# A change to a kernel

A Trainium2 kernel in raw Bass. Each change is traced through the code before it is run; then its result is given, and at the end why.

## The inputs

From the reference program:

~~~python
kernel_name = 'mk_decoder_postln_d4_seqx_r4_2deed3'
~~~

The reference program's inputs, by name, type and shape:

~~~text
x: float32 [4, 1024, 256]
ctx_1024: float32 [4, 77, 256]
fside_BxS2_0: float32 [4, 77]
L0_attn_W_qkv: float32 [768, 256]
L0_attn_b_qkv: float32 [768]
L0_attn_W_proj: float32 [256, 256]
L0_attn_b_proj: float32 [256]
L0_attn_s_act_qkv: float32 []
L0_attn_zp_act_qkv: float32 []
L0_attn_s_w_qkv: float32 [768]
L0_attn_zp_w_qkv: float32 [768]
L0_attn_s_attn: float32 []
L0_attn_zp_attn: float32 []
L0_attn_s_act_proj: float32 []
L0_attn_zp_act_proj: float32 []
L0_attn_s_w_proj: float32 [256]
L0_attn_zp_w_proj: float32 [256]
L0_xattn_Wq: float32 [256, 256]
L0_xattn_Wk: float32 [256, 256]
L0_xattn_Wv: float32 [256, 256]
L0_xattn_Wo: float32 [256, 256]
L0_ffn_wg: float32 [256, 8]
L0_ffn_w_gate: float32 [8, 256, 1024]
L0_ffn_w_down: float32 [8, 1024, 256]
L1_attn_Wq: float32 [256, 256]
L1_attn_bq: float32 [256]
L1_attn_Wk: float32 [256, 256]
L1_attn_bk: float32 [256]
L1_attn_Wv: float32 [256, 256]
L1_attn_bv: float32 [256]
L1_attn_q_scale: float32 [16]
L1_attn_q_bias: float32 [16]
L1_attn_k_scale: float32 [16]
L1_attn_k_bias: float32 [16]
L1_attn_v_scale: float32 [16]
L1_attn_v_bias: float32 [16]
L1_attn_Wo: float32 [256, 256]
L1_attn_bo: float32 [256]
L1_ffn_wqkv: float32 [2, 256, 1536]
L1_ffn_q_scale: float32 [2, 64]
L1_ffn_k_scale: float32 [2, 64]
L1_ffn_wo: float32 [2, 512, 256]
L1_ffn_ln_g: float32 [2, 256]
L1_ffn_ln_b: float32 [2, 256]
L1_ffn_w1: float32 [2, 256, 1364]
L1_ffn_b1: float32 [2, 1364]
L1_ffn_w2: float32 [2, 682, 256]
L1_ffn_b2: float32 [2, 256]
L2_attn_norm_w: float32 [256]
L2_attn_in_proj_w: float32 [1024, 256]
L2_attn_conv_w: float32 [512, 1, 4]
L2_attn_conv_b: float32 [512]
L2_attn_x_proj_w: float32 [96, 512]
L2_attn_dt_proj_w: float32 [512, 64]
L2_attn_dt_proj_b: float32 [512]
L2_attn_A_log: float32 [512, 16]
L2_attn_D: float32 [512]
L2_attn_out_proj_w: float32 [256, 512]
L2_xattn_W: float32 [256, 512]
L2_xattn_b: float32 [256]
L2_ffn_W_fc: float32 [1024, 256]
L2_ffn_W_proj: float32 [256, 1024]
L3_attn_Wq: float32 [256, 256]
L3_attn_bq: float32 [256]
L3_attn_Wk: float32 [256, 64]
L3_attn_bk: float32 [64]
L3_attn_Wv: float32 [256, 64]
L3_attn_bv: float32 [64]
L3_attn_Wc: float32 [64, 64]
L3_attn_We: float32 [64, 64]
L3_attn_Wo: float32 [256, 256]
L3_attn_bo: float32 [256]
L3_attn_gamma: float32 [256]
L3_attn_beta: float32 [256]
L3_xattn_Wq: float32 [256, 256]
L3_xattn_Wkv: float32 [256, 512]
L3_xattn_Wout: float32 [256, 256]
L3_xattn_bout: float32 [256]
L3_ffn_w_queries: float32 [256, 256]
L3_ffn_keys: float32 [4, 128, 2, 32]
L3_ffn_down_embed: float32 [4096, 256]
L3_ffn_up_embed: float32 [4096, 256]
L3_ffn_w_gate: float32 [512, 256]
L3_ffn_w_up: float32 [512, 256]
L3_ffn_w_down: float32 [256, 512]
~~~

## The kernel

This version passes the check below. Parts that the changes do not touch are left out, as marked.

~~~python
from contextlib import ExitStack, contextmanager
import concourse.bass as bass
from concourse import mybir
F32 = mybir.dt.float32
BF16 = mybir.dt.bfloat16
U32 = mybir.dt.uint32
U8 = mybir.dt.uint8
ALU = mybir.AluOpType
ACT = mybir.ActivationFunctionType
AX = mybir.AxisListType
P = 128
BATCH, SEQ, DIM = 4, 1024, 256
TOKENS = BATCH * SEQ
CTX = 77
FC = DIM // P
GROUP = 512
GROUPS = TOKENS // GROUP
HEADS, HEAD = 16, 16
SLOT = 32
PACK = P // SLOT
HGS = HEADS // PACK
PADDED = HEADS * SLOT
TILES = SEQ // P
# ... lines 24 to 26 left out
C_ID, C_MEAN, C_ONES, C_HEADMEAN, C_DEN, C_FART, C_FARN, C_KEEPT, C_BEFORE = (P * n for n in range(9))
# ... lines 28 to 51 left out
    def then(instruction):
        count[0] += 1
        instruction.then_inc(sem, 1)
        eng.wait_ge(sem, count[0])
# ... lines 56 to 66 left out
        self.xt = ctx.enter_context(sbuf(nc, "residual", [P, FC, TOKENS], F32))
        self.const = ctx.enter_context(sbuf(nc, "constants", [P, C_END], F32))
        self.id_bf, self.far_t, self.far_n = (ctx.enter_context(sbuf(nc, n, [P, P], BF16)) for n in ("identity_bf16", "far_t_bf16", "far_n_bf16"))
        self.eps = ctx.enter_context(sbuf(nc, "epsilons", [P, 4], F32))
        self.z = ctx.enter_context(sbuf(nc, "norm_sum", [P, 2, FC, GROUP], F32))
        self.sq = ctx.enter_context(sbuf(nc, "norm_squares", [P, 2, FC, GROUP], F32))
        self.root = ctx.enter_context(sbuf(nc, "norm_root", [P, 2, GROUP // P], F32))
    def keep_semaphore(self, name):
        return self.ctx.enter_context(self.nc.semaphore(name))
    def c(self, start, n=P):
        return self.const[:, start:start + n]
def add_norm(chip, toks, psum, product=None, ready=None, bias=None, affine=None, keeps=1.0, beside=None, zero_mean=False):
    nc, z, sq, root = chip.nc, chip.z, chip.sq, chip.root
# ... lines 80 to 167 left out
def centre_products(chip, weights, biases=()):
# ... lines 169 to 195 left out
def fake_quant(nc, then, tmp, level, src, scalars, out):
    inv, zero, scale = (scalars[:, n:n + 1] for n in range(3))
    then(nc.vector.tensor_scalar(tmp, src, inv, zero, ALU.mult, ALU.add))
    then(nc.vector.tensor_scalar(level, tmp, 0.0, QMAX, ALU.max, ALU.min))
    return nc.vector.tensor_scalar(out, level, zero, scale, ALU.subtract, ALU.mult)
PARTS = 3
PAIRS = [(0, 0), (0, 1), (0, 2), (1, 0), (1, 1), (2, 0)]
STACK = len(PAIRS) * HEAD
HALF_HEADS = P // HEAD
HALVES = SEQ // GROUP
PER_HALF = GROUP // P
# ... lines 207 to 213 left out
def split_attention(chip, mode, params, key_bias=None, norm=None, quant=None):
    nc, io = chip.nc, chip.io
    w, wo, b_qk, v_bias, bo = params
    quantised, normed, causal, cross = (mode == m for m in ("quant", "normed", "causal", "cross"))
    own, context, maxed = not cross, cross or causal, not quantised
# ... lines 219 to 225 left out
    def items(half):
        out = [(None, 0)] if context else []
        if own:
            tiles = PER_HALF * (half + 1) if causal else TILES
            out += [(kt, max(0, kt - PER_HALF * half) * P if causal else 0) for kt in range(tiles)]
        return out
    slots = [(g, half, kt, off) for g in range(HGS) for half in range(HALVES) for kt, off in items(half)]
    last_slot = {(g, half): n for n, (g, half, _, _) in enumerate(slots)}
    diagonal = lambda half, kt: causal and kt is not None and kt >= PER_HALF * half
    def first_pass(g):
        out = []
        for qt in range(TILES):
            if context:
                out.append((qt, None, None))
# ... lines 240 to 249 stand in the diff
        out += [("vproj", m, nx, j) for j in range(HALVES)] if own else []
        if normed:
            out += [("vars", m, nx, t) for t in range(sides)]
            out += [(kind, m, nx) for kind in ("vsquares", "vsum", "roots", "inverse", "wide")]
            for t in range(sides):
                out += [("spread", m, nx, t, j) for j in range(HALVES)] + [("split", m, nx, t)]
            out.append(("vaffine", m, nx))
# ... lines 257 to 262 stand in the diff
        for n, (g, half, kt, off) in enumerate(slots):
            s = n % per_group
            if s == 0:
                ahead = prepare(1, 0) if g == 0 else prepare(0, 1) if has_next and g == HGS // 2 else []
            target, nx = ((g + 1) % HGS, (g + 1) // HGS)
            jobs = first_pass(target) if maxed and (not nx or has_next) else []
            spread = max(1, per_group - 3)
            share = jobs[len(jobs) * s // spread:len(jobs) * (s + 1) // spread] if s < spread else []
            take = lambda: [ahead.pop(0) for _ in range(min(at_once, len(ahead))) if s or cross]
            order += due.pop(n, [])
            order.append(("scores", n, 0))
            while turned:
                order.append(("scaled",) + turned.pop(0))
            cuts = [len(share) // 5, 3 * len(share) // 5]
            order += take() + maxima(target, nx, share[:cuts[0]])
            order.append(("scores", n, 1))
            order += maxima(target, nx, share[cuts[0]:cuts[1]])
            if n:
                order.append(("values", n - 1))
                if last_slot[slots[n - 1][:2]] == n - 1:
                    order.append(("raw",) + slots[n - 1][:2])
                    due.setdefault(n + sums_after, []).append(("sums",) + slots[n - 1][:2])
                    done = slots[n - 1][:2]
                    due.setdefault(n + normal_after - (1 if own else 0), []).append(("den_wide",) + done)
                    due.setdefault(n + normal_after, []).append(("normal",) + done)
                    if not quantised:
                        due[n + normal_after].append(("scaled",) + done)
            order += take() + maxima(target, nx, share[cuts[1]:])
            late = [s_ for s_ in due.get(n + 1, []) if s_[0] == "normal"] if quantised else []
            for s_ in late:
                due[n + 1].remove(s_)
                order.append(s_)
                turned.append(s_[1:])
            if jobs and s == min(spread, per_group - 1):
                order.append(("turn", target, nx))
        for n in sorted(due):
            order += due[n]
            if quantised:
                order += [("scaled",) + s_[1:] for s_ in due[n] if s_[0] == "normal"]
        last = slots[-1][:2]
        return order + [("values", len(slots) - 1)] + [(kind,) + last for kind in ("raw", "sums", "den_wide", "normal", "scaled")]
    first_order = prepare(0, 1) + (maxima(0, 1, first_pass(0)) + [("turn", 0, 1)] if maxed else [])
    with ExitStack() as ctx:
        sb = lambda name, shape, dt=F32: ctx.enter_context(sbuf(nc, name, shape, dt))
# ... lines 307 to 318 stand in the diff
        wide_inverse = sb("wide_inverse", [P, raws, PER_HALF * PACK, SLOT])
        stage = chip.z
        room = chip.sq[:, :, :, :].rearrange("p n c t -> p n (c t)")
        features = sb("features", [P, sides, SEQ])[:, :, :] if normed else room
        squares = wide_root = room
        scratch = [nc.dram_tensor(f"{mode}_parts_{t}", (PARTS, DIM, SEQ), BF16).ap() for t in range(2)]
        if own:
# ... lines 326 to 342 left out
        with step(nc, "set set_by_pool dve_step") as (block, set_, set_by_pool, dve_step):
# ... lines 344 to 355 left out
            def _(dve):
# ... lines 357 to 361 left out
                if quantised:
                    then = in_order(dve, dve_step)
                    zero, zero_bf, row = inverse[:, 0, 0:1], parts[:, 0, 0:1], inverse[:, 0, 1:2]
                    then(nc.vector.tensor_copy(zero, quant[:, 2:3]))
                    then(nc.vector.memset(row, 0.0))
                    for p in range(PARTS):
                        then(nc.vector.tensor_copy(zero_bf, zero))
                        then(nc.vector.tensor_tensor(zero, zero, zero_bf, ALU.subtract))
                        then(nc.vector.scalar_tensor_tensor(out=row, in0=zero_bf, scalar=chip.c(C_PARTROW + p, 1), in1=row,
                                                            op0=ALU.mult, op1=ALU.add))
# ... lines 372 to 378 stand in the diff
            ring = {step_: r for r, step_ in enumerate(s for s in order if s[0] in ring_kinds)}
            turns = place
            prepared = [(s[1], s[2]) for s in order if s[0] == "project" and s[3:] == (0, 0)]
            batch_of = lambda nx: b_next if nx else b
            quick = b is None or cross
            raw_index = lambda step_: HALVES * step_[1] + step_[2]
            heads_of = lambda m: slice(m * HALF_HEADS, (m + 1) * HALF_HEADS)
# ... lines 386 to 397 stand in the diff
                    _, m, nx, t = step_
                    count = sides * k_of(step_) + t
                    if normed:
                        eng.wait_ge(affine_ready, HALVES * (count + 1))
                    else:
                        eng.wait_ge(ring_read, ring[("project", m, nx, t, HALVES - 1)] + 1)
# ... lines 404 to 409 left out
                    ops.tensor_tensor(parts[:, 2, :], own_f, parts[:, 1, :], ALU.subtract).then_inc(parts_ready, 1)
                def stage_free(eng, step_):
                    if k_of(step_):
                        eng.wait_ge(ring_ready, last_read[k_of(step_) - 1] + 1)
                @block.tensor
                def _(pe):
                    def ring_bank(step_):
                        r = ring[step_]
                        if r >= 2:
                            pe.wait_ge(ring_read, r - 1)
                        return r_ps[:, r % 2, :]
                    def stacks_ready(g, nx):
                        m = g * PACK // HALF_HEADS
                        if (m, nx) in prepared:
                            pe.wait_ge(stacked[m], 16 * len(PAIRS) * sides)
                            if context:
                                k = prepared.index((m, nx)) + 1
                                pe.wait_ge(now_ready, (2 if cross else 1) * k)
                                if not cross:
                                    pe.wait_ge(keys_loaded, 16 * len(PAIRS) * k)
                    for step_ in order:
                        kind = step_[0]
# ... lines 432 to 438 stand in the diff
                        elif kind == "vproj":
                            _, m, nx, j = step_
                            out = ring_bank(step_)
                            for i in range(PER_HALF):
                                for c in range(FC):
                                    last = nc.tensor.matmul(out[:, i * P:(i + 1) * P], x(c, j)[:, i * P:(i + 1) * P], w[:, 2, c, m * P:(m + 1) * P],
                                                            start=(c == 0), stop=(c == FC - 1))
                            last.then_inc(ring_ready, 1)
                        elif kind == "vars":
                            _, m, nx, t = step_
                            out = ring_bank(step_)
                            pe.wait_ge(squares_ready, place[("squares", m, nx, t)] + 1)
# ... lines 451 to 506 left out
                        elif kind == "values":
# ... lines 508 to 512 left out
                            if own and n == old_slots:
                                pe.wait_ge(ring_read, ring[("vproj", 1, 0, HALVES - 1)] + 1)
                                if normed:
                                    pe.wait_ge(v_done, place[("vaffine", 1, 0)] + 1)
                            if first and g:
                                pe.wait_ge(raw_ready, HALVES * (g - 1) + half + 1)
                            for i in range(PACK):
                                h = PACK * g + i
                                vals = values_now[:, h, :] if kt is None else v[:, kt, h, :]
                                last = nc.tensor.matmul(o_ps[SLOT * i:SLOT * (i + 1), half, off:GROUP], vals,
                                                        probs[0:k_rows, n % 2, i // 2, i % 2, off:GROUP], start=first, stop=final)
                            last.then_inc(outputs_added, 1)
                        elif kind == "sums":
                            _, g, half = step_
                            out = ring_bank(step_)
                            pe.wait_ge(raw_ready, HALVES * g + half + 1)
                            for t in range(PER_HALF):
# ... lines 530 to 535 stand in the diff
                            pe.wait_ge(wide_ready, HALVES * g + half + 1)
                            for t in range(PER_HALF):
                                spread = wide_inverse[:, half % raws, t * PACK:(t + 1) * PACK, :].rearrange("p h r -> p (h r)")
                                last = nc.tensor.transpose(out[:, t * P:(t + 1) * P], spread, chip.c(C_ID))
                            last.then_inc(ring_ready, 1)
                @block.scalar
                def _(act):
# ... lines 543 to 552 stand in the diff
                            if k_of(step_):
                                before = prepared[k_of(step_) - 1]
                                act.wait_ge(ring_ready, ring[("spread",) + before + (sides - 1, HALVES - 1)] + 1)
                            nc.scalar.activation(squares[:, t, :], features[:, t, :], ACT.Square).then_inc(squares_ready, 1)
                        elif kind == "vsquares":
                            _, m, nx = step_
                            act.wait_ge(ring_read, ring[("vproj", m, nx, HALVES - 1)] + 1)
                            act.wait_ge(ring_ready, ring[("vars", m, nx, 0)] + 1)
                            nc.scalar.activation(squares[:, 0, :].rearrange("p (t h d) -> p t h d", t=TILES, d=HEAD), v[:, :, heads_of(m), 0:HEAD],
                                                 ACT.Square).then_inc(v_squares, 1)
                        elif kind == "roots":
                            _, m, nx = step_
                            act.wait_ge(ring_read, ring[("vars", m, nx, sides - 1)] + 1)
                            act.wait_ge(v_summed, k_of(step_) + 1)
                            nc.scalar.activation(head_root[:, :, :, :], head_root[:, :, :, :], ACT.Sqrt, bias=chip.eps[:, 1:2]).then_inc(roots_ready, 1)
# ... lines 568 to 576 left out
                        elif kind == "scores":
# ... lines 578 to 581 left out
                            if n >= 2:
                                act.wait_ge(outputs_added, n - 1)
                            dst = probs[0:k_rows, n % 2, pair, :, off:GROUP]
                            if quantised:
                                act.wait_ge(scores_read, e + 1)
                                nc.scalar.activation(dst, levels[:, e % 2, :, :], ACT.Exp, bias=quant[:, 4:5], scale=scale).then_inc(probs_ready, 1)
                            else:
                                act.wait_ge(scores_ready, e + 1)
                                nc.scalar.activation(dst, s_ps[0:k_rows, 2 * (e % 2):2 * (e % 2) + 2, off:GROUP], ACT.Exp,
                                                     scale=scale).then_inc(probs_ready, 1)
                        elif kind == "raw":
                            _, g, half = step_
                            act.wait_ge(outputs_added, last_slot[(g, half)] + 1)
                            before = raw_index(step_) - raws
# ... lines 596 to 601 stand in the diff
                            nc.scalar.activation(wide_inverse[:, half % raws, :, :], inverse[:, half % raws, :].rearrange("p (n o) -> p n o", o=1)
                                                 .to_broadcast((P, PER_HALF * PACK, SLOT)), ACT.Copy).then_inc(wide_ready, 1)
                @block.vector
                def _(dve):
                    then = in_order(dve, dve_step)
                    tt, ts, copy = nc.vector.tensor_tensor, nc.vector.tensor_scalar, nc.vector.tensor_copy
                    for step_ in order:
                        kind = step_[0]
                        held = ("normal",) + step_[1:] if kind == "scaled" else step_
                        if held in ring and kind != "normal":
                            r = ring[held]
                            src = r_ps[:, r % 2, :]
# ... lines 614 to 623 stand in the diff
                                dve.wait_ge(parts_ready, sides * k_of(step_))
                            factor = quant[:, 1:2] if quantised and t == 0 else 1.0
                            ts(features[:, t, j * GROUP:(j + 1) * GROUP], src, factor, b_qk[:, t, m:m + 1], ALU.mult, ALU.add).then_inc(ring_read, 1)
                        elif kind == "split" and quick:
                            split(dve, nc.vector, then, step_)
                        elif kind == "vproj":
                            _, m, nx, j = step_
                            if nx and b is not None:
                                dve.wait_ge(outputs_added, old_slots)
                            out = v[:, j * PER_HALF:(j + 1) * PER_HALF, heads_of(m), 0:HEAD]
                            rows_ = src.rearrange("p (t h d) -> p t h d", t=PER_HALF, d=HEAD)
                            if v_bias is None:
                                copy(out, rows_).then_inc(ring_read, 1)
                            else:
                                bias = v_bias[:, m * P:(m + 1) * P].rearrange("p (o h d) -> p o h d", o=1, d=HEAD).to_broadcast((P, PER_HALF, HALF_HEADS, HEAD))
# ... lines 639 to 660 left out
                        elif kind == "max":
# ... lines 662 to 665 left out
                            else:
                                cols = min(GROUP, (qt + 1) * P - j * GROUP) if causal else GROUP
                                at = j + kinds - HALVES
                                nc.vector.reduce_max(row_max[:, i, qt, at:at + 1], src[:, 0:cols], AX.X).then_inc(ring_read, 1)
                        elif kind == "turn":
# ... lines 671 to 680 left out
                            dve.wait_ge(ring_ready, r + 1)
                            if turns[step_]:
                                dve.wait_ge(top_written, 16 * turns[step_])
                            copy(top_rows[:, :], src[0:PARTS * PACK * TILES, 0:P]).then_inc(ring_read, 1)
                        elif kind == "scores" and quantised:
                            _, n, pair = step_
                            e = 2 * n + pair
                            dve.wait_ge(scores_ready, e + 1)
# ... lines 689 to 694 stand in the diff
                        elif kind == "scaled":
                            _, g, half = step_
                            out = ot[:, place[step_] % 2, :]
                            if place[step_] >= 2:
                                dve.wait_ge(heads_joined[place[step_] % 2], 16 * PACK * (place[step_] // 2))
                            tt(out, raw_out[:, half % raws, :], src, ALU.mult).then_inc(ring_read, 1)
                            if quantised:
                                dve.wait_ge(ring_read, r + 1)
                                fake_quant(nc, then, out, byte_room[:, 0:GROUP], out, quant[:, 5:8], out).then_inc(scaled_ready, 1)
                @block.gpsimd
                def _(pool):
                    then = in_order(pool, pool_step)
                    tt, copy = nc.gpsimd.tensor_tensor, nc.gpsimd.tensor_copy
                    for step_ in order:
# ... lines 709 to 720 left out
                        elif kind == "vaffine":
# ... lines 722 to 724 left out
                            wide = lambda n: norm[1][:, n, :].rearrange("p (o u d) -> p o u d", o=1, u=1).to_broadcast((P, TILES, HALF_HEADS, HEAD))
# ... lines 726 to 728 left out
                def _(sp):
                    for step_ in order:
# ... lines 731 to 745 left out
                        elif kind == "turn":
                            g = step_[1]
                            sp.wait_ge(ring_read, ring[step_] + 1)
                            sp.dma_start(top_dram.rearrange("p i (q n) -> (p i q) n", n=P), top_rows[:, :]).then_inc(top_written, 16)
                            sp.wait_ge(top_written, 16 * (turns[step_] + 1))
                            sp.dma_start(q_stack[max_row:rows, PACK * g:PACK * (g + 1), :], top_dram).then_inc(top_loaded, 16)
                        elif kind == "scaled":
                            _, g, half = step_
                            if quantised:
# ... lines 755 to 760 stand in the diff
                                             ot[SLOT * i:SLOT * i + HEAD, place[step_] % 2, :]).then_inc(heads_joined[place[step_] % 2], 16)
                    for m, nx in prepared:
                        sp.wait_ge(stacked[m], 16 * len(PAIRS) * sides)
                    if context and not cross:
                        sp.wait_ge(keys_loaded, 16 * len(PAIRS) * len(prepared))
                    joins = sum(1 for s in order if s[0] == "scaled")
                    for now_joined in heads_joined if joins else ():
                        sp.wait_ge(now_joined, 16 * PACK * joins // 2)
# ... lines 769 to 786 stand in the diff
    width = BATCH * CTX
    with banks(nc, "context_psum", [P, 2 + BATCH, GROUP], F32) as ps, step(
            nc, "projected features_ready parts_ready bias_parts written bias_written stacked values_ready dve_step") as (
            block, projected, features_ready, parts_ready, bias_parts, written, bias_written, stacked, values_ready, dve_step):
        bias_at = 2 * width
# ... lines 792 to 811 left out
        def _(dve):
            then = in_order(dve, dve_step)
            jobs = []
# ... lines 815 to 829 left out
        def _(sp):
            if key_bias is not None:
                sp.wait_ge(bias_parts, 1)
                at = nc.dram_tensor(f"{mode}_bias_parts", (PARTS, width), BF16).ap()
# ... lines 834 to 848 left out
def load_split(chip, ctx, layer, v_bias=True):
    nc, io = chip.nc, chip.io
    sb = lambda name, shape: ctx.enter_context(sbuf(nc, name, shape, F32))
    w = sb("split_w", [P, 3, FC, DIM])
    wo = sb("split_wo", [P, FC, DIM])
    b_qk = sb("split_b", [P, 2, FC])
    bo = sb("split_bo", [P, FC])
# ... lines 856 to 861 left out
def quantised_attention(chip):
    nc, io = chip.nc, chip.io
    with ExitStack() as ctx:
        sb = lambda name, shape: ctx.enter_context(sbuf(nc, name, shape, F32))
        params = load_split(chip, ctx, "L0_attn")
        w, wo, b_qk, _, _ = params
        ten = sb("scalars", [P, 8])
        quant = sb("quant", [P, 11])
        quant_x = quant[:, 8:11]
        with ExitStack() as early:
# ... lines 872 to 880 left out
            with step(nc, "dve_step") as (block, dve_step):
                @block.vector
                def _(dve):
# ... lines 884 to 898 left out
                    jobs = [(w[:, t, c, :], inv[:, t, :], sw[:, 1, t, :], sw[:, 0, t, :]) for t in range(3) for c in range(FC)]
# ... lines 900 to 917 left out
def normed_attention(chip):
    nc, io = chip.nc, chip.io
    with ExitStack() as ctx:
        sb = lambda name, shape: ctx.enter_context(sbuf(nc, name, shape, F32))
        params = load_split(chip, ctx, "L1_attn")
        w, _, b_qk, v_bias, _ = params
# ... lines 924 to 927 left out
        with banks(nc, "bias_means", [P, 2 * FC], F32) as mean_ps, step(nc, "means_ready dve_step") as (block, means_ready, dve_step):
# ... lines 929 to 933 left out
            def _(dve):
                then = in_order(dve, dve_step)
                heads = [w[:, :, :, :].rearrange("p t c (h d) -> p (t c h) d", d=HEAD), v_bias[:, :].rearrange("p (h d) -> p h d", d=HEAD)]
                at = 0
# ... lines 938 to 954 left out
KV_HEADS = 4
REPEAT = HEADS // KV_HEADS
def linear_attention(chip):
    nc, io = chip.nc, chip.io
    with ExitStack() as ctx:
        sb = lambda name, shape: ctx.enter_context(sbuf(nc, name, shape, F32))
# ... lines 961 to 963 left out
        wo, bo = sb("linear_wo", [P, REPEAT, DIM]), sb("linear_bo", [P, FC])
# ... lines 965 to 986 left out
def linear_features(chip, b, wq, bq, wkv, bkv, wc, wk, wkv_up, q_f, k_f, k_rows, v_rows):
    nc = chip.nc
    part = lambda j: slice(j * GROUP, (j + 1) * GROUP)
# ... lines 990 to 993 left out
    jobs = queries[:4] + keys + rows + queries[4:]
# ... lines 995 to 1068 left out
def linear_chunks(chip, q_f, k_f, k_rows, v_rows, ot):
    nc = chip.nc
    with ExitStack() as ctx:
        sb = lambda name, shape: ctx.enter_context(sbuf(nc, name, shape, F32))
        masked = sb("masked_products", [P, 2, KV_HEADS, GROUP])
        state = sb("linear_state", [P, 2, P])
        raw = sb("linear_raw", [P, 2, GROUP])
        inverse, wide = sb("linear_inverse", [P, 2, KV_HEADS * REPEAT]), sb("linear_inverse_wide", [P, 2, KV_HEADS * REPEAT, SLOT])
# ... lines 1077 to 1081 left out
        own = lambda g: slice(SLOT * g, SLOT * g + HEAD)
        with step(nc, "products_ready masked_ready state_summed state_ready out_ready raw_ready sums_ready inverse_ready wide_ready spread_ready out_done dve_step") as (
# ... lines 1084 to 1086 left out
            def _(pe):
# ... lines 1088 to 1110 left out
                def sums(c):
# ... lines 1112 to 1118 left out
                def spread(c):
# ... lines 1120 to 1183 left out
def context_mlp(chip):
    nc, io = chip.nc, chip.io
    with ExitStack() as ctx:
        rows = ctx.enter_context(sbuf(nc, "context_rows", [CTX, BATCH, DIM], F32))
        stage = ctx.enter_context(sbuf(nc, "context_stage", [P, FC, CTX], F32))
# ... lines 1189 to 1216 left out
def concat_context(chip):
    nc, io = chip.nc, chip.io
    with ExitStack() as ctx:
        sb = lambda name, shape: ctx.enter_context(sbuf(nc, name, shape, F32))
        w = sb("concat_w", [P, 2 * FC, DIM])
        bias = sb("concat_b", [P, FC])
        sums = sb("context_sums", [P, FC, BATCH])
# ... lines 1224 to 1251 left out
def spiking_ffn(chip):
# ... lines 1253 to 1255 left out
    steps, beta, threshold = 5, 0.9, 1.0
    with ExitStack() as ctx:
        sb = lambda name, shape: ctx.enter_context(sbuf(nc, name, shape, F32))
        w1, w2 = sb("fc_w", [P, FC, inner]), sb("proj_w", [P, ic, DIM])
        h = sb("hidden", [P, ic, GROUP])
        y, mem, spike, total = (sb(n, [P, FC, GROUP]) for n in ("drive", "membrane", "spike", "spikes"))
# ... lines 1262 to 1312 left out
EXPERTS, EXPERT_INNER = 8, 1024
CAPACITY = 2 * TOKENS // EXPERTS
TOKEN_TILES = TOKENS // P
ROUND_EXPERTS = 4
def token_rows(chip, rows, logits=None, gate_w=None):
    nc = chip.nc
    per = GROUP // P
    with ExitStack() as ctx:
        stage = ctx.enter_context(sbuf(nc, "token_stage", [P, FC, GROUP], F32))
# ... lines 1322 to 1347 left out
def route(chip, logits, place, scatter_to, gates):
    nc = chip.nc
    E, N = EXPERTS, TOKEN_TILES
    with ExitStack() as ctx:
        sb = lambda name, shape: ctx.enter_context(sbuf(nc, name, shape, F32))
# ... lines 1353 to 1357 left out
        total = sb("tile_totals", [P, 2, 2, N, E])
        slot = sb("slots", [P, 2, N])
# ... lines 1360 to 1363 left out
        wide = lambda t: t.rearrange("p (n o) -> p n o", o=1).to_broadcast((P, N, E))
# ... lines 1365 to 1433 left out
    slots = EXPERTS * CAPACITY
# ... lines 1435 to 1438 left out
        sb = lambda name, shape, dt=F32: ctx.enter_context(sbuf(nc, name, shape, dt))
        place, scatter_to = sb("place", [P, 2, TOKEN_TILES], U32), sb("scatter_to", [P, 2, TOKEN_TILES], U32)
# ... lines 1441 to 1565 left out
    sb = lambda name, shape, dt=F32: ctx.enter_context(sbuf(nc, name, shape, dt))
    gathered = [chip.keep_semaphore(f"gathered_{t}") for t in range(tiles)]
    got = sb("got", [P, tiles, 2, DIM])
    at = sb("place_now", [P, tiles, 2], U32)
# ... lines 1570 to 1608 left out
WIDE_HEADS, WIDE = 8, 64
INNER = WIDE_HEADS * WIDE
# ... lines 1611 to 1616 left out
        sb = lambda name, shape: ctx.enter_context(sbuf(nc, name, shape, F32))
# ... lines 1618 to 1656 left out
    H2, HP, half, late = 2 * WIDE_HEADS, WIDE_HEADS // 2, WIDE // 2, 3
    oc = INNER // P
    with ExitStack() as ctx:
        sb = lambda name, shape, dt=F32: ctx.enter_context(sbuf(nc, name, shape, dt))
        wqkv = sb("wide_w", [P, FC, 3 * INNER])
        wo = sb("wide_wo", [P, oc, DIM])
# ... lines 1663 to 1668 left out
        root = sb("qk_root", [P, 2, H2])
        qk, qk_cos = (sb(n, [P, 2, H2, WIDE]) for n in ("qk", "qk_cos"))
        squares, qk_sin = (t[:, :, :, :].rearrange("p n c t -> p n (c t)").rearrange("p n (h d) -> p n h d", d=WIDE) for t in (chip.z, chip.sq))
        qk_t = sb("qk_t", [P, 4, 2, HP, P])
        values = sb("wide_values", [P, 4, INNER])
# ... lines 1674 to 1982 left out
        sb = lambda name, shape: ctx.enter_context(sbuf(nc, name, shape, F32))
# ... lines 1984 to 1989 left out
        h, sq, root = chip.z, chip.sq, chip.root
        gate = sb("gate", [P, 2, GROUP])
        hidden = sb("gated_hidden", [P, 2, HC, GROUP])
        after = sb("gated_after", [P, FC, TOKENS])
# ... lines 1994 to 2089 left out
STATES, TAPS, RANK = 16, 4, 64
SC = 2 * DIM // P
# ... lines 2092 to 2096 left out
        sb = lambda name, shape: ctx.enter_context(sbuf(nc, name, shape, F32))
# ... lines 2098 to 2199 left out
        sb = lambda name, shape: ctx.enter_context(sbuf(nc, name, shape, F32))
# ... lines 2201 to 2328 left out
        sb = lambda name, shape: ctx.enter_context(sbuf(nc, name, shape, F32))
        decay, state, term = (sb(n, [P, 2, SEQ]) for n in ("decay", "state", "term"))
        scaled = sb("added_rows", [P, 2, TILES, P])
# ... lines 2332 to 2334 left out
        total = STATES * SC
        half = lambda j: slice(j * GROUP, (j + 1) * GROUP)
# ... lines 2337 to 2415 left out
KEYS, TOP, SIDES, RHEADS, RDIM = 128, 8, 2, 4, 32
# ... lines 2417 to 2422 left out
        sb = lambda name, shape, dt=F32: ctx.enter_context(sbuf(nc, name, shape, dt))
# ... lines 2424 to 2433 left out
        b["stage"], b["q_t"] = sb("r_stage", [P, FC, GROUP]), sb("r_queries", [P, SIDES, GROUP])
# ... lines 2435 to 2437 left out
        b["sums"] = sb("r_sums", [P, RHEADS, TOP, TOP])
# ... lines 2439 to 2475 left out
    order = [("gate", 0, 0), ("hide", 0, 0)]
# ... lines 2477 to 2489 left out
    order = [s for s in order if (ahead if s[0] in ahead_kinds else current)]
# ... lines 2491 to 2525 left out
                            last = nc.tensor.transpose(rows_ps[:, t // 2, at:at + P], b["stage"][:, c, t * P:(t + 1) * P], chip.c(C_ID))
# ... lines 2527 to 2691 left out
    half = np.arange(0, WIDE, 2, dtype=f)
# ... lines 2693 to 2695 left out
    base = ((half + f(0.4 * WIDE)) / f(1.4 * WIDE)).astype(f)
# ... lines 2697 to 2747 left out
        chip = Chip(nc, ctx, io)
        chip.ctx_t = ctx.enter_context(sbuf(nc, "context", [P, FC, BATCH * CTX], F32))
# ... lines 2750 to 2816 left out
    half = DIM // 4
# ... lines 2818 to 2856 left out
~~~

## The check

Each version is built for the chip and then run in the instruction-level simulator with its race detector on. The run must end, and the outputs must be finite and agree with the reference within bounds. A version can fail by a data race, a semaphore race, a deadlock, NaN or inf, wrong values, a read of memory that it has not written, or a refusal by the build. The simulator fills memory that was never written with NaN and refuses most reads of bytes that still belong to an earlier tile. The race detector takes semaphore waits and drains, with what follows from them, as order. Queue order serves between TensorE's matmuls and transposes, except in the row-tile case below; on another engine it does not order a compute instruction's write after an earlier compute instruction's read, whatever the distance. It also counts as data races, when nothing orders them, two engines on one PSUM bank and 32-partition quadrant, reads included; two matmuls from different row tiles of one tiling mode into one bank and quadrant; and two Pool instructions in which different Q7 cores both read or both write the same 16 partitions, the cores being counted from each operand's start partition. A wait on an engine's compute instruction covers its earlier compute instructions. Most reads of SBUF or PSUM bytes last written under another tensor's name are refused, padding included.

## Change 1, to the kernel above

~~~diff
--- before.py
+++ after.py
@@ -240,10 +240,11 @@
             if own:
                 out += [(qt, i, j) for i in range(PACK) for j in range(1 + qt // PER_HALF if causal else HALVES)]
         return out
-    ring_kinds = ("project", "vproj", "vars", "spread", "max", "turn", "sums", "normal")
+    ring_kinds = ("project", "vproj", "vars", "spread", "max", "turn", "sums", "normal", "out", "out_mean", "out_var", "out_spread")
+    stage_pieces = 1 if cross else HALVES * FC
     per_group = len(slots) // HGS
     def prepare(m, nx):
-        out = [("stage", m, nx)] + ([("contexts", m, nx)] if context else [])
+        out = [("stage", m, nx, piece) for piece in range(stage_pieces)] + ([("contexts", m, nx)] if context else [])
         for t in range(sides):
             out += [("project", m, nx, t, j) for j in range(HALVES)]
             out += [("squares", m, nx, t)] if normed else [("split", m, nx, t)]
@@ -257,6 +258,71 @@
         return out
     def maxima(g, nx, jobs):
         return [("max", g, nx) + job for job in jobs]
+    def staggered(at, m, nx):
+        where = [(at + piece, ("stage", m, nx, piece)) for piece in range(stage_pieces)]
+        if context:
+            where.append((at, ("contexts", m, nx)))
+        if not normed:
+            steps = [("project", m, nx, 0, 0), ("project", m, nx, 0, 1), ("split", m, nx, 0), ("project", m, nx, 1, 0), ("project", m, nx, 1, 1),
+                     ("split", m, nx, 1), ("vproj", m, nx, 0), ("vproj", m, nx, 1)]
+            return where + list(zip((at + k for k in (2, 4, 5, 6, 8, 9, 11, 13)), steps))
+        steps = [("project", m, nx, 0, 0), ("project", m, nx, 0, 1), ("project", m, nx, 1, 0), ("squares", m, nx, 0), ("project", m, nx, 1, 1),
+                 ("vproj", m, nx, 0), ("squares", m, nx, 1), ("vars", m, nx, 0), ("vproj", m, nx, 1), ("vars", m, nx, 1), ("vsquares", m, nx),
+                 ("vsum", m, nx), ("roots", m, nx), ("inverse", m, nx), ("wide", m, nx), ("spread", m, nx, 0, 0), ("spread", m, nx, 0, 1),
+                 ("split", m, nx, 0), ("spread", m, nx, 1, 0), ("spread", m, nx, 1, 1), ("split", m, nx, 1), ("vaffine", m, nx)]
+        return where + list(zip((at + k for k in (2, 3, 5, 5, 6, 8, 8, 9, 11, 12, 12, 14, 16, 18, 20, 22, 23, 24, 25, 26, 27, 27)), steps))
+    def finishing():
+        where = [(1, ("out", 0, 0)), (2, ("out", 0, 1)), (4, ("out", 1, 0)), (5, ("out", 1, 1))]
+        later = 0
+        if quantised:
+            where += [(4, ("out_mean", 0)), (7, ("out_mean", 1))]
+            later = 2
+        return where + [(4 + later, ("out_squares", 0)), (7 + later, ("out_squares", 1)), (7 + later, ("out_var", 0)), (9 + later, ("out_var", 1)),
+                        (11 + later, ("out_root",)), (13 + later, ("out_inverse",)), (15 + later, ("out_spread", 0)), (16 + later, ("out_spread", 1))]
+    dve_cost = {"project": 0.75, "vproj": 0.7, "vars": 0.25, "vsum": 1.2, "inverse": 2.7, "spread": 1.45, "sums": 0.2, "scaled": 0.7,
+                "out": 0.75, "out_mean": 1.4, "out_var": 0.2, "out_inverse": 0.2, "out_spread": 1.4}
+    def own_order(has_next, finish):
+        places = 3 * per_group
+        plan = {}
+        def put(n, place, step_):
+            plan.setdefault(3 * n + place, []).append(step_)
+        if finish:
+            for place, step_ in finishing():
+                put(0, place, step_)
+        for place, step_ in staggered(6 if finish else 3, 1, 0) + (staggered(3 * (HGS // 2 * per_group) + 3, 0, 1) if has_next else []):
+            put(0, place, step_)
+        for (g, half), n in last_slot.items():
+            put(n + 1, 2, ("raw", g, half))
+            put(n + 2, 2, ("sums", g, half))
+            put(n + 3, 1, ("den_wide", g, half))
+            put(n + 3 if quantised else n + 4, 2 if quantised else 1, ("normal", g, half))
+            put(n + 4, 0 if quantised else 1, ("scaled", g, half))
+        for g in range(HGS):
+            target, nx = (g + 1) % HGS, (g + 1) // HGS
+            jobs = first_pass(target) if maxed and (not nx or has_next) else []
+            if not jobs:
+                continue
+            cost = lambda job: 0.2 + (PACK * CTX if job[1] is None else min(GROUP, (job[0] + 1) * P - job[2] * GROUP) if causal else GROUP) / 960
+            last = places - 9
+            base = places * g
+            other = [sum(dve_cost.get(step_[0], 0) for step_ in plan.get(base + q, [])) for q in range(last)]
+            total, done = sum(other) + sum(cost(job) for job in jobs), 0.0
+            for q in range(last):
+                done += other[q]
+                while jobs and (q == last - 1 or done + cost(jobs[0]) / 2 <= total * (q + 1) / last):
+                    done += cost(jobs[0])
+                    plan.setdefault(base + q, []).append(("max", target, nx) + jobs.pop(0))
+            plan.setdefault(base + last, []).append(("turn", target, nx))
+        order = []
+        for n in range(len(slots) + 5):
+            live = n < len(slots)
+            order += [("scores", n, 0)] if live else []
+            order += plan.get(3 * n, [])
+            order += [("scores", n, 1)] if live else []
+            order += plan.get(3 * n + 1, [])
+            order += [("values", n - 1)] if 0 < n <= len(slots) else []
+            order += plan.get(3 * n + 2, [])
+        return order
     def main_order(has_next):
         order, due, turned = [], {}, []
         sums_after, normal_after, at_once = (2, 4, 2 if maxed else 1) if own else (1, 2, len(prepare(0, 0)))
@@ -307,12 +373,12 @@
         q_stack = sb("query_stack", [rows, HEADS, SEQ], BF16)
         ot = sb("heads_out", [P, 2, GROUP])
         joined = sb("joined_heads", [P, FC, SEQ])
+        out_sq = sb("out_squares", [P, HALVES, FC, GROUP]) if own else None
         probs = sb("probs", [P, 2, 2, 2, GROUP])
         parts = sb("parts", [P, PARTS, SEQ], BF16)
         if quantised:
             levels = sb("levels", [P, 2, 2, GROUP], U8)
-            byte_room = sb("byte_room", [P, FC * SEQ], U8)
-            byte_stage = byte_room[:, :].rearrange("p (j c t) -> p j c t", j=HALVES, c=FC)
+            byte_room = sb("byte_room", [P, GROUP], U8)
         raws = HALVES if cross else 1
         raw_out = sb("raw_out", [P, raws, GROUP])
         inverse = sb("inverse", [P, raws, PER_HALF * PACK])
@@ -372,7 +438,7 @@
                     then(nc.vector.tensor_scalar(k_stack[STACK:rows, :, :], k_stack[STACK:rows, :, :], row[STACK:rows, :], None, ALU.mult))
         if context:
             context_stacks(chip, mode, params, key_bias, joined, parts, context_parts, keys_c, values_c)
-        def attend(order, b, b_next, s_ps, r_ps, o_ps):
+        def attend(order, b, b_next, b_before, s_ps, r_ps, o_ps):
             place = {}
             for step_ in order:
                 place[step_] = sum(1 for other in place if other[0] == step_[0])
@@ -386,12 +452,15 @@
             old_slots = HGS // 2 * per_group
             with step(nc, "staged now_ready keys_loaded squares_ready v_squares v_summed roots_ready inverse_ready root_wide affine_ready v_scaled v_done "
                           "parts_ready written stacked_0 stacked_1 ring_ready ring_read top_ready top_written top_loaded scores_ready "
-                          "scores_read probs_ready outputs_added raw_ready wide_ready scaled_ready joined_0 joined_1 dve_step pool_step") as (
+                          "scores_read probs_ready outputs_added raw_ready wide_ready scaled_ready joined_0 joined_1 "
+                          "out_centred out_squared out_root_ready out_inverse_ready dve_step pool_step") as (
                     block, staged, now_ready, keys_loaded, squares_ready, v_squares, v_summed, roots_ready, inverse_ready, root_wide, affine_ready, v_scaled, v_done,
                     parts_ready, written, stacked_0, stacked_1, ring_ready, ring_read, top_ready, top_written, top_loaded, scores_ready,
-                    scores_read, probs_ready, outputs_added, raw_ready, wide_ready, scaled_ready, joined_0, joined_1, dve_step, pool_step):
+                    scores_read, probs_ready, outputs_added, raw_ready, wide_ready, scaled_ready, joined_0, joined_1,
+                    out_centred, out_squared, out_root_ready, out_inverse_ready, dve_step, pool_step):
                 stacked, heads_joined = (stacked_0, stacked_1), (joined_0, joined_1)
                 x = lambda c, j: stage[:, j, c, :]
+                x_of = lambda batch_, j, c: chip.xt[:, c, bass.ds(batch_ * SEQ + j * GROUP, GROUP)]
                 k_of = lambda step_: prepared.index((step_[1], step_[2]))
                 last_read = [max(r for s, r in ring.items() if s[0] in ("project", "vproj") and (s[1], s[2]) == which) for which in prepared]
                 def split(eng, ops, then, step_):
@@ -432,7 +501,7 @@
                         if kind == "project":
                             _, m, nx, t, j = step_
                             out = ring_bank(step_)
-                            pe.wait_ge(staged, k_of(step_) + 1)
+                            pe.wait_ge(staged, stage_pieces * k_of(step_) + (1 if cross else FC * (j + 1)))
                             for c in range(FC):
                                 last = nc.tensor.matmul(out, w[:, t, c, m * P:(m + 1) * P], x(c, j), start=(c == 0), stop=(c == FC - 1))
                             last.then_inc(ring_ready, 1)
@@ -530,6 +599,34 @@
                                 last = nc.tensor.matmul(out[:, t * PACK:(t + 1) * PACK], raw_out[:, half % raws, t * P:(t + 1) * P],
                                                         chip.c(C_DEN)[:, 0:P:SLOT], start=True, stop=True)
                             last.then_inc(ring_ready, 1)
+                        elif kind == "out":
+                            _, j, c = step_
+                            out = ring_bank(step_)
+                            for k in range(FC):
+                                last = nc.tensor.matmul(out, wo[:, k, c * P:(c + 1) * P], joined[:, k, j * GROUP:(j + 1) * GROUP], start=(k == 0), stop=(k == FC - 1))
+                            last.then_inc(ring_ready, 1)
+                        elif kind == "out_mean":
+                            j = step_[1]
+                            out = ring_bank(step_)
+                            pe.wait_ge(ring_read, ring[("out", j, FC - 1)] + 1)
+                            for c in range(FC):
+                                last = nc.tensor.matmul(out, chip.c(C_MEAN), x_of(b_before, j, c), start=(c == 0), stop=(c == FC - 1))
+                            last.then_inc(ring_ready, 1)
+                        elif kind == "out_var":
+                            j = step_[1]
+                            out = ring_bank(step_)
+                            pe.wait_ge(out_squared, FC * (j + 1))
+                            for t in range(PER_HALF):
+                                for c in range(FC):
+                                    last = nc.tensor.matmul(out[:, t:t + 1], out_sq[:, j, c, t * P:(t + 1) * P], chip.c(C_MEAN, 1), start=(c == 0), stop=(c == FC - 1))
+                            last.then_inc(ring_ready, 1)
+                        elif kind == "out_spread":
+                            j = step_[1]
+                            out = ring_bank(step_)
+                            pe.wait_ge(out_inverse_ready, 1)
+                            for t in range(PER_HALF):
+                                last = nc.tensor.matmul(out[:, t * P:(t + 1) * P], chip.root[:, j, t:t + 1].to_broadcast((P, P)), chip.c(C_ID), start=True, stop=True)
+                            last.then_inc(ring_ready, 1)
                         elif kind == "normal":
                             _, g, half = step_
                             out = ring_bank(step_)
@@ -543,10 +640,13 @@
                     for step_ in order:
                         kind = step_[0]
                         if kind == "stage" and not quantised:
-                            _, m, nx = step_
+                            _, m, nx, piece = step_
                             stage_free(act, step_)
-                            now = chip.xt[:, :, bass.ds(batch_of(nx) * SEQ, SEQ)].rearrange("p c (j t) -> p j c t", j=HALVES)
-                            nc.scalar.activation(stage[:, :, :, :], now, ACT.Copy).then_inc(staged, 1)
+                            if cross:
+                                now = chip.xt[:, :, bass.ds(batch_of(nx) * SEQ, SEQ)].rearrange("p c (j t) -> p j c t", j=HALVES)
+                                nc.scalar.activation(stage[:, :, :, :], now, ACT.Copy).then_inc(staged, 1)
+                            else:
+                                nc.scalar.activation(x(piece % FC, piece // FC), x_of(batch_of(nx), piece // FC, piece % FC), ACT.Copy).then_inc(staged, 1)
                         elif kind == "squares":
                             _, m, nx, t = step_
                             act.wait_ge(ring_read, ring[("project", m, nx, t, HALVES - 1)] + 1)
@@ -596,6 +696,17 @@
                             if before >= 0:
                                 act.wait_ge(ring_read, ring[("normal", before // HALVES, before % HALVES)] + 1)
                             nc.scalar.activation(raw_out[:, half % raws, :], o_ps[:, half, :], ACT.Copy).then_inc(raw_ready, 1)
+                        elif kind == "out_squares":
+                            j = step_[1]
+                            if quantised:
+                                act.wait_ge(out_centred, FC * (j + 1))
+                            else:
+                                act.wait_ge(ring_read, ring[("out", j, FC - 1)] + 1)
+                            for c in range(FC):
+                                nc.scalar.activation(out_sq[:, j, c, :], x_of(b_before, j, c), ACT.Square).then_inc(out_squared, 1)
+                        elif kind == "out_root":
+                            act.wait_ge(ring_read, ring[("out_var", HALVES - 1)] + 1)
+                            nc.scalar.activation(chip.root[:, :, :], chip.root[:, :, :], ACT.Sqrt, bias=chip.eps[:, 0:1]).then_inc(out_root_ready, 1)
                         elif kind == "den_wide":
                             _, g, half = step_
                             act.wait_ge(ring_read, ring[("sums", g, half)] + 1)
@@ -614,10 +725,10 @@
                             if kind != "turn":
                                 dve.wait_ge(ring_ready, r + 1)
                         if kind == "stage" and quantised:
-                            _, m, nx = step_
+                            _, m, nx, piece = step_
                             stage_free(dve, step_)
-                            now = chip.xt[:, :, bass.ds(batch_of(nx) * SEQ, SEQ)].rearrange("p c (j t) -> p j c t", j=HALVES)
-                            fake_quant(nc, then, stage[:, :, :, :], byte_stage, now, quant[:, 8:11], stage[:, :, :, :]).then_inc(staged, 1)
+                            part = x(piece % FC, piece // FC)
+                            fake_quant(nc, then, part, byte_room[:, 0:GROUP], x_of(batch_of(nx), piece // FC, piece % FC), quant[:, 8:11], part).then_inc(staged, 1)
                         elif kind == "project":
                             _, m, nx, t, j = step_
                             if k_of(step_):
@@ -689,6 +800,31 @@
                             if e >= 2:
                                 dve.wait_ge(probs_ready, e - 1)
                             ts(levels[:, e % 2, :, :], s_ps[:, 2 * (e % 2):2 * (e % 2) + 2, :], 0.0, QMAX, ALU.max, ALU.min).then_inc(scores_read, 1)
+                        elif kind == "out":
+                            _, j, c = step_
+                            part = x_of(b_before, j, c)
+                            nc.vector.scalar_tensor_tensor(out=part, in0=src, scalar=bo[:, c:c + 1], in1=part, op0=ALU.add, op1=ALU.add).then_inc(ring_read, 1)
+                        elif kind == "out_mean":
+                            j = step_[1]
+                            for c in range(FC):
+                                part = x_of(b_before, j, c)
+                                last = tt(part, part, src, ALU.subtract)
+                                last.then_inc(out_centred, 1)
+                            dve.wait_ge(out_centred, FC * (j + 1))
+                            dve.sem_inc(ring_read, 1)
+                        elif kind == "out_var":
+                            copy(chip.root[:, step_[1], :], src[:, 0:PER_HALF]).then_inc(ring_read, 1)
+                        elif kind == "out_inverse":
+                            dve.wait_ge(out_root_ready, 1)
+                            nc.vector.reciprocal(chip.root[:, :, :], chip.root[:, :, :]).then_inc(out_inverse_ready, 1)
+                        elif kind == "out_spread":
+                            j = step_[1]
+                            for c in range(FC):
+                                part = x_of(b_before, j, c)
+                                last = tt(part, part, src, ALU.mult)
+                                if c < FC - 1:
+                                    then(last)
+                            last.then_inc(ring_read, 1)
                         elif kind == "sums":
                             _, g, half = step_
                             nc.vector.reciprocal(inverse[:, half % raws, :], src[:, 0:PER_HALF * PACK]).then_inc(ring_read, 1)
@@ -755,6 +891,8 @@
                                 sp.wait_ge(scaled_ready, place[step_] + 1)
                             else:
                                 sp.wait_ge(ring_read, ring[("normal", g, half)] + 1)
+                            if b_before is not None and not place[step_]:
+                                sp.wait_ge(ring_ready, ring[("out", HALVES - 1, FC - 1)] + 1)
                             for i in range(PACK):
                                 at = (PACK * g + i) % HALF_HEADS * HEAD
                                 sp.dma_start(joined[at:at + HEAD, PACK * g // HALF_HEADS, half * GROUP:(half + 1) * GROUP],
@@ -769,18 +907,24 @@
                     made = sum(1 for s in order if s[0] == "turn")
                     if made:
                         sp.wait_ge(top_loaded, 16 * made)
-        def batch(order, b, b_next):
+        def batch(order, b, b_next, b_before=None, closes=True):
             with banks(nc, "scores", [P, 4, GROUP], F32) as s_ps, banks(nc, "ring", [P, 2, GROUP], F32) as r_ps, \
                     banks(nc, "outputs", [P, 2, GROUP], F32) as o_ps:
-                attend(order, b, b_next, s_ps, r_ps, o_ps)
-            if b is not None:
+                attend(order, b, b_next, b_before, s_ps, r_ps, o_ps)
+            if b is not None and closes:
                 with banks(nc, "norm_psum", [P, 8, GROUP], F32) as norm_ps:
                     add_norm(chip, [bass.ds(b * SEQ + j * GROUP, GROUP) for j in range(HALVES)], norm_ps,
                              product=(wo, lambda j, k: joined[:, k, j * GROUP:(j + 1) * GROUP]), bias=bo, zero_mean=not quantised)
         batch(first_order, None, 0)
-        with nc.Fori(0, BATCH - 1) as b:
-            batch(main_order(True), b, b + 1)
-        batch(main_order(False), BATCH - 1, None)
+        if cross:
+            with nc.Fori(0, BATCH - 1) as b:
+                batch(main_order(True), b, b + 1)
+            batch(main_order(False), BATCH - 1, None)
+        else:
+            batch(own_order(True, False), 0, 1, closes=False)
+            with nc.Fori(1, BATCH - 1) as b:
+                batch(own_order(True, True), b, b + 1, b - 1, closes=False)
+            batch(own_order(False, True), BATCH - 1, None, BATCH - 2)
 def context_stacks(chip, mode, params, key_bias, f, parts, scratch, keys_c, values_c):
     nc = chip.nc
     w = params[0]
~~~

### Trace

1. The hunks in order.
 - `ring_kinds` gains out, out_mean, out_var and out_spread. `stage` becomes `stage_pieces` steps (4 for self-attention, 1 for cross).
 - New `staggered`, `finishing` and `own_order` place every step by position 3·n+place.
 - `out_sq` is a new [P,2,2,512] F32 tile, 8192 B per partition. `byte_room` shrinks from 2048 to 512 B.
 - `attend` gains `b_before`, four semaphores and `x_of`.
 - PE: `project` waits on `staged` by piece, and the four out kinds write ring banks.
 - ACT: staging by piece, `out_squares`, `out_root`.
 - DVE: quantised staging by piece, and the out kinds update `chip.xt` and `chip.root`.
 - SP: the first join waits for the last `out` matmul.
 - `batch` gains `closes`. Self-attention runs batch 0, a loop over 1..2, then batch 3.

2. Staging. Pieces run j=0,c=0; j=0,c=1; j=1,c=0; j=1,c=1. `project` for j waits `stage_pieces * k_of(step_) + FC * (j + 1)`: 2 and 4 for k=0, 6 and 8 for k=1. These match the pieces that write `x(c, j)`. A restage calls `stage_free`, which waits for the last project or vproj matmul of the earlier preparation. `byte_room[:, 0:GROUP]` is exactly the 512 bytes left in the tile. In `fake_quant` the first two instructions go through `then`, so each stage of the chain is waited for. This closes.

3. `out`. PE reads `joined`, written by SP in the previous batch; the closing waits on `heads_joined` at the end of the SP block cover it. SP rewrites `joined` only after `sp.wait_ge(ring_ready, ring[("out", HALVES - 1, FC - 1)] + 1)`, and PE matmuls complete in order, so the matmuls of all four `out` steps are over. The DVE add has one PSUM input (`src`) and one SBUF input (`part`), which is legal for VectorE.

4. `out_mean`, quantised. PE waits for the DVE add before reading `x_of`, and DVE waits for PE's matmul, so the in-place subtraction follows the add. The bank is released by `dve.sem_inc(ring_read, 1)` after `dve.wait_ge(out_centred, FC * (j + 1))`. That wait covers both subtractions and all earlier DVE work, so the sequencer's increment cannot pass an earlier one.

5. `out_var` to `out_spread`. `out_squared` reaches 2 and then 4, matching the PE waits. Both root halves are copied before `out_root`, which waits for the second. Reciprocal waits for the Sqrt, and PE waits for the reciprocal. The multiplication writes `x_of` after the squares have read it, through `out_squared`, the variance and the root. This closes.

6. Ring order. PE frees a bank by `if r >= 2: pe.wait_ge(ring_read, r - 1)`, a plain count. The count is right only if DVE reads ring entries in ring order. One entry is read elsewhere: `held = ("normal",) + step_[1:] if kind == "scaled"`, so the bank filled at `normal` is read at `scaled`. Question: can `own_order` put another ring step between them?

7. Non-quantised: `normal` and `scaled` are both put at n+4, place 1, one straight after the other, with maxima appended later. Nothing falls between them. Closed for normed and causal.

8. Quantised: `normal` is put at n+3, place 2, position 3n+11; `scaled` at n+4, place 0, position 3n+12. HGS = 16/4 = 4. There is no context and 8 key tiles, so per_group = 2·8 = 16 and there are 64 slots. `last_slot` is 7, 15, 23, 31, 39, 47, 55, 63. The `scaled` positions are 33, 57, 81, 105, 129, 153, 177, 201.

9. Positions of the staggered steps. The first preparation starts at 3 or 6 and ends by 19, and `finishing` ends at 18, so none meets 33. The second starts at `3 * (HGS // 2 * per_group) + 3` = 3·32+3 = 99. The offsets (2, 4, 5, 6, 8, 9, 11, 13) give 101, 103, 104, 105, 107, 108, 110, 112. Offset 6 carries `("project", m, nx, 1, 0)`, so it sits at 105, the same position as `scaled` for g=1, half=1 (n=31).

10. Order within position 105. The staggered loop calls `put` before the `last_slot` loop, so `plan[105]` is [project(0,1,1,0), scaled(1,1)]. `normal(1,1)` is at 104. The emitted order is therefore normal, scores(35,0), project, scaled(1,1). Call normal's ring index r; project has r+1.

11. DVE by hand. Before these steps ring_read = r. DVE reaches project first, waits ring_ready ≥ r+2, reads bank (r+1)%2 and raises ring_read to r+1. It then reaches `scaled`, whose `tt(out, raw_out[...], src, ALU.mult).then_inc(ring_read, 1)` would raise it to r+2. Directly after comes `dve.wait_ge(ring_read, r + 1)`, meant to wait for that `tt`. The value r+1 is already there from project, so the wait passes with the multiplication still in flight.

12. Consequence one. `fake_quant(nc, then, out, byte_room[:, 0:GROUP], out, ...)` reads and writes `out` at once after that `tt`. The Trainium skill, on the Vector engine, states that the drain does not make a same-engine read after write safe without a semaphore. No other wait stands between the two, so the pair is unordered on every schedule.

13. Consequence two. The next ring step on PE is project(0,1,1,1) at 107, index r+2, in bank r%2. It waits ring_read ≥ r+1, which project's read already meets. `scaled` may still be reading that bank, and the scores and values steps between wait only on work earlier than `scaled`. That is a second race, on PSUM. The SP joins wait on `scaled_ready` and do not help.

14. Could a build fault come first? The shapes and engines of the new operands are legal as traced. The space total cannot be formed, since many tiles are left out; the quantised growth is 8192 − 1536 = 6656 B. No wait found needs a later step, so no cycle shows.

15. Weighing. The misplaced `project` is met in batch 0 of the quantised layer, since `own_order(True, False)` has `has_next` true. The unordered read of `out` after its `tt` is certain; the bank overwrite follows the same miscount. The forecast is a data race.

Verdict before the run: it fails with a data race (chance of passing: 5 in 100).

### Result

The version failed with a data race.

~~~text
RaceCondition: Single-core race (core 0)
READ(heads_out_348) without proper synchronization with prior op WRITE(heads_out_348) which is DVE instruction #226, but this READ is only synchronized with DVE instructions through #225.
Prior Instruction I-2178 : DVE TensorTensor wait:S[joined_1]>=64 out=[dt.float32@heads_out_348_set+512:[[1024, 128], [1, 512]]] in=[dt.float32@raw_out_355_set:[[512, 128], [1, 512]], dt.float32@ring_566_set+512:[[1024, 128], [1, 512]]] op=AluOpType.mult  update:S[ring_read]++1
Current Instruction I-2180 : DVE TensorScalarPtr wait:S[ring_read]>=16 out=[dt.float32@heads_out_348_set+512:[[1024, 128], [1, 512]]] in=[dt.float32@heads_out_348_set+512:[[1024, 128], [1, 512]], dt.float32@quant_160_set+5:[[11, 128], [1, 1]], dt.float32@quant_160_set+6:[[11, 128], [1, 1]]] op0=AluOpType.mult reverse0=False op1=AluOpType.add reverse1=False apply_transpose=False is_tensor_scalar_addr=False is_scalar_tensor_tensor=False is_tensor_tensor_scan=False negate_second_output=False  update:S[dve_step]++1
~~~

## Trying a fix

Steps 9 to 11 found it: `joined_1>=64` marks scaled(1,1), and `ring_read>=16` is its r + 1 with r = 15, already met by project(0,1,1,0). That project must not stand between `normal` and `scaled`; offset 7 puts it at 106 and keeps `normal` early for the PE.

~~~diff
--- before.py
+++ after.py
@@ -266,5 +266,5 @@
             steps = [("project", m, nx, 0, 0), ("project", m, nx, 0, 1), ("split", m, nx, 0), ("project", m, nx, 1, 0), ("project", m, nx, 1, 1),
                      ("split", m, nx, 1), ("vproj", m, nx, 0), ("vproj", m, nx, 1)]
-            return where + list(zip((at + k for k in (2, 4, 5, 6, 8, 9, 11, 13)), steps))
+            return where + list(zip((at + k for k in (2, 4, 5, 7, 8, 9, 11, 13)), steps))
         steps = [("project", m, nx, 0, 0), ("project", m, nx, 0, 1), ("project", m, nx, 1, 0), ("squares", m, nx, 0), ("project", m, nx, 1, 1),
                  ("vproj", m, nx, 0), ("squares", m, nx, 1), ("vars", m, nx, 0), ("vproj", m, nx, 1), ("vars", m, nx, 1), ("vsquares", m, nx),
~~~

Between positions 104 and 105 no ring step now separates `normal` from `scaled`, so `ring_read` reaches 16 only through the multiplication, and bank 1 is released after its read. The other quantised pairs meet no project or vproj. The causal layer shares the offsets, but its `normal` and `scaled` stay adjacent. Order inside the preparation is unchanged and no space is added. The remaining risk is a hidden fault in the new out steps or in left-out lines. Chance of passing: 80 in 100.

The patched version passed the check.

The run confirms that the one moved offset removes the race and that no second fault stops the check; the patched version was not run on a chip. The patch cures the fault: `scaled` reads its bank before the project is reached. It adds no wait and gives up only one place in the project's schedule. No other quantised pair has a ring step between its two positions, but nothing in `own_order` enforces that if offsets change again.

## Why change 1 failed

The deciding rule is in the code: `ring_read` is a plain count, so a value of it shows that one entry has been read, to PE or to DVE's own wait in `scaled`, only if DVE reads follow ring order. Before the change, `main_order` put the quantised `normal` last in its slot and `scaled` right after the next `scores`, ahead of `take()`. With eight slots per half no due `sums` fell between either, so no ring step could separate them.

A chip may be harmed: the Trainium skill's Vector engine page measures stale last columns when a DVE operation copies the tail that the operation just before it wrote, with no semaphore between them. Here the second operation reads the whole row that the one before it wrote, the tail included.

The trace in hindsight. The forecast was right. Steps 8 to 11 decided it, and they hold. Step 13's claim that the scores and values steps "wait only on work earlier than `scaled`" rests partly on left-out lines; its PSUM overwrite (ring index 17, bank 1) is likely, but the failing run stopped before showing it. The patched version does not have it, since `scaled` reads the bank before the project raises the count. Step 4's claim about `sem_inc` was not tested by the failing run, which stopped in the first batch, where there is no `out_mean`. The patched version ran the later batches with it and passed.

To carry over. When a change reschedules steps that share a ring guarded by one running count, check that the reader consumes entries in ring order, especially where a bank is filled at one step and read at a later one.
